# A change to a kernel

A Trainium2 kernel in raw Bass. Each change is traced through the code before it is run; then its result is given, and at the end why.

## The inputs

From the reference program:

~~~python
kernel_name = 'mk_gnn_resnorm_d1_gnn_r64_60270e'
_drawn_inputs = setup_inputs
def setup_inputs(seed: int=0):
    np.random.seed(seed)
    _w = jnp.asarray
    def _rec_inputs():
        import jax
        import jax.numpy as jnp
        _gk = jax.random.key(seed)
        x = -0.000202 + 1 * jax.random.normal(jax.random.fold_in(_gk, 1), (50000, 128), jnp.float32)
        src = jax.random.randint(jax.random.fold_in(_gk, 2), (12500,), 0, 50000, jnp.int32)
        dst = jnp.minimum((50000 * jax.random.uniform(jax.random.fold_in(_gk, 3), (12500,)) ** 2.0).astype(jnp.int32), 49999)
        _o = jnp.argsort(dst, stable=True)
        src = src[_o]
        dst = dst[_o]
        edge_attr_128 = -5.16925e-05 + 1.00005 * jax.random.normal(jax.random.fold_in(_gk, 11), (12500, 128), jnp.float32)
        return (x, src, dst, edge_attr_128)
    x, src, dst, edge_attr_128 = _rec_inputs()
    def _L0_gnn_setup():
        import jax, jax.numpy as jnp
        import numpy as np
        N_NODES = 50000
        N_EDGES = 12500
        X_DIM = 128
        HID = 128
        IN_CH = X_DIM + HID
        OUT_CH = 128
        key = jax.random.key(seed)
        ks = jax.random.split(key, 10)
        x = jax.random.normal(ks[0], (N_NODES, X_DIM), dtype=jnp.float32)
        edge_index = jax.random.randint(ks[1], (2, N_EDGES), 0, N_NODES, dtype=jnp.int64)
        edge_attr = jax.random.normal(ks[2], (N_EDGES, HID), dtype=jnp.float32)
        def lin(k, fan_in, fan_out):
            k1, k2 = jax.random.split(k)
            bound = 1.0 / np.sqrt(fan_in)
            W = jax.random.uniform(k1, (fan_in, fan_out), minval=-bound, maxval=bound, dtype=jnp.float32)
            b = jax.random.uniform(k2, (fan_out,), minval=-bound, maxval=bound, dtype=jnp.float32)
            return (W, b)
        W0, b0 = lin(ks[3], IN_CH, HID)
        W2, b2 = lin(ks[4], HID, HID)
        W3, b3 = lin(ks[5], HID, OUT_CH)
        return {'x': x, 'edge_index': edge_index, 'edge_attr': edge_attr, 'W0': W0, 'b0': b0, 'W2': W2, 'b2': b2, 'W3': W3, 'b3': b3}
    _L0_gnn_all = _L0_gnn_setup()
    _L0_gnn_in = {k: v for k, v in _L0_gnn_all.items() if k in ('W0', 'b0', 'W2', 'b2', 'W3', 'b3')}
    del _L0_gnn_all
    return {'x': x, 'src': src, 'dst': dst, 'edge_attr_128': edge_attr_128, 'L0_gnn_W0': _L0_gnn_in['W0'], 'L0_gnn_b0': _L0_gnn_in['b0'], 'L0_gnn_W2': _L0_gnn_in['W2'], 'L0_gnn_b2': _L0_gnn_in['b2'], 'L0_gnn_W3': _L0_gnn_in['W3'], 'L0_gnn_b3': _L0_gnn_in['b3']}
def setup_inputs(seed=0):
    import zlib
    import numpy as np
    out = dict(_drawn_inputs(seed))
    spreads = {}
    factors = {'L0_gnn_b0': 5.114}
    for name, (base, spread) in spreads.items():
        noise = np.random.default_rng([zlib.crc32(name.encode()), seed]).standard_normal(out[name].shape)
        drawn = base * np.exp(spread * noise) if base else spread * noise
        out[name] = jnp.asarray(drawn.astype(out[name].dtype))
    for name, factor in factors.items():
        out[name] = (out[name] * factor).astype(out[name].dtype)
    return out
~~~

## The kernel

This version passes the check below. Parts that the changes do not touch are left out, as marked.

~~~python
from contextlib import ExitStack
import concourse.bass as bass
from concourse import mybir
ALU = mybir.AluOpType
ACT = mybir.ActivationFunctionType
AX_X = mybir.AxisListType.X
F32 = mybir.dt.float32
BF16 = mybir.dt.bfloat16
I32 = mybir.dt.int32
P = 128
J = 4
EPS = 1e-5
SKIP = 65536.0
ID_BITS = 14
KEY_MASK = 65535
SIGN = 31
TOP = 2 ** 30
PAD = 2.0 ** 127
def gnn_resnorm(nc, x, src, attr, W0, b0, W2, b2, W3, b3, x_items, pairs, word_rows, key_rows, out):
    N, F = x.shape
    E = src.shape[0]
    EP = 125
    EC = E // EP
    assert F == P and E == EP * EC and EC % J == 0 and EC <= P
    assert N <= KEY_MASK and N < SKIP and E <= 2 ** ID_BITS and E < P * P
    ROWS = J * P
    COLS = J * EP
    ND = -(-N // ROWS)
    NE = EC // J
    WORD_ROWS = -(-E // P)
    ROW_BITS = 9
    assert ROWS == 1 << ROW_BITS
    SLOTS = 4
    SUM_SLOTS = 3
    AHEAD = 3
    Z = 3
    H = 3
    X = 7
    ROOT_SLOTS = 2
    DENSE_BETWEEN = 2
    ITEMS = [("dense", d) for d in range(ND - DENSE_BETWEEN * (NE - 1))]
    for g in range(NE):
        ITEMS.append(("edge", g))
        if g < NE - 1:
            ITEMS += [("dense", len(ITEMS) - g - 1 + n) for n in range(DENSE_BETWEEN)]
    LAST = len(ITEMS)
    ITEMS.append(("last", 0))
    NI = len(ITEMS)
    DENSE_AT = [c for c in range(NI) if ITEMS[c][0] == "dense"]
    EDGE_AT = [c for c in range(NI) if ITEMS[c][0] == "edge"]
    assert [ITEMS[c][1] for c in DENSE_AT] == list(range(ND)) and [ITEMS[c][1] for c in EDGE_AT] == list(range(NE))
    ALONE = 6
    ROOTS = [(c, c + 1) for c in range(0, NI - ALONE, 2)] + [(c,) for c in range(NI - ALONE, NI)]
    ROOT_OF = [r for r in range(len(ROOTS)) for c in ROOTS[r]]
    assert [c for items in ROOTS for c in items] == list(range(NI))
    LOG = 7
    def distances(k, low, high):
        return [1 << b for b in reversed(range(k)) if low <= b < high]
    first = sum(([("flip", k - 1, 0)] * (k > 1) + [("compare", k, d) for d in distances(k, 0, LOG)]
                 for k in range(1, LOG + 1)), [])
    GROUP = 4
    GROUPS = [first[n:n + GROUP] for n in range(0, len(first), GROUP)]
    TURNED = []
    for k in range(LOG + 1, 2 * LOG + 1):
        for run_of in ([("flip", k - 1, 0)] + [("compare", k, d >> LOG) for d in distances(k, LOG, 2 * LOG)],
                       [("take", k, 0)] + [("compare", k, d) for d in distances(k, 0, LOG)]):
            TURNED.append(len(GROUPS))
            half = len(run_of) if len(run_of) <= GROUP else -(-len(run_of) // 2)
            GROUPS += [run_of[n:n + half] for n in range(0, len(run_of), half)]
    DONE = [1]
    for group in GROUPS:
        DONE.append(DONE[-1] + len(group))
    NET_AT = [1]
    for group in GROUPS:
        NET_AT.append((NET_AT[-1] + len(group)) % 2)
    OUT_STEP = [c + 7 if len(ROOTS[ROOT_OF[c]]) == 2 else c + 6 for c in range(NI)]
    SORT_AT = 1
    KEY_AT = SORT_AT + len(GROUPS)
    TURN_AT = KEY_AT + 3
    SHIFT_AT = KEY_AT
    MASK_LEAD = 3
    PAIR_X = {2 + 3 * g // 2: g for g in range(NE)}
    PAIR_ATTR = {2 + g: g for g in range(NE)}
    SUM_LEAD = 2
    SUM_AT = [EDGE_AT[g] - SUM_LEAD - (g == NE - 1) for g in range(NE)]
    SUMS = {SUM_AT[g]: g for g in range(NE)}
    END_AT = SUM_AT[-1] + 1
    STEPS_END = NI + 7
    FUSED_FROM = 8
    FUSED_TO = TURN_AT + 6
    WARM_UP = 6
    PROMPT = min(d for d in range(ND) if OUT_STEP[DENSE_AT[d]] > DENSE_AT[ND - 1 - AHEAD])
    assert max(PAIR_X) + 4 < min(SUMS) and TURN_AT + 4 < min(SUMS) - MASK_LEAD
    assert SUM_AT[-1] > EDGE_AT[-2] - 1 and END_AT + 2 == EDGE_AT[-1] and EDGE_AT[-1] + 1 == LAST
    with ExitStack() as ctx:
        def sb(name, shape, dt=F32):
            return ctx.enter_context(nc.sbuf_tensor(name, shape, dt))
        def psum(name):
            return ctx.enter_context(nc.psum_tensor(name, [P, J * P], F32))
        def sem(name):
            return ctx.enter_context(nc.semaphore(name))
        side_ps = psum("side_ps")
        l1_ps = [psum(f"l1_ps{k}") for k in range(2)]
        l2_ps = [psum(f"l2_ps{k}") for k in range(2)]
        z_ps = [psum(f"z_ps{k}") for k in range(Z)]
        w0x = sb("w0x", [P, P])
        w0e = sb("w0e", [P, P])
        w2 = sb("w2", [P, P])
        w3 = sb("w3", [P, P])
        w3c = sb("w3c", [P, P])
        b_in = sb("b_in", [P, 3])
        w3_sum = sb("w3_sum", [P, 1])
        w3_mean = sb("w3_mean", [P, 1])
        minus_one = sb("minus_one", [P, 1])
        bias_x = sb("bias_x", [P, 1])
        bias1 = sb("bias1", [P, 1])
        neg_b0 = sb("neg_b0", [P, 1])
        b0_plus = sb("b0_plus", [P, 1])
        neg_bias1 = sb("neg_bias1", [P, 1])
        bias2 = sb("bias2", [P, 1])
        neg_bias2 = sb("neg_bias2", [P, 1])
        bias_rest = sb("bias_rest", [P, 1])
        bias_low = sb("bias_low", [P, 1], BF16)
        bias_parts = sb("bias_parts", [P, 3])
        bias_rows = sb("bias_rows", [P, P], BF16)
        ones_row = sb("ones_row", [P, J * P], BF16)
        eps = sb("eps", [P, 1])
        diff_i = sb("diff_i", [P, P], I32)
        diff = sb("diff", [P, P])
        prow_i = sb("prow_i", [P, 1], I32)
        prow_f = sb("prow_f", [P, 1])
        ident = sb("ident", [P, P])
        center = sb("center", [P, P])
        zeros = sb("zeros", [P, P])
        next_row = sb("next_row", [P, P])
        first_row = sb("first_row", [P, P])
        last_row = sb("last_row", [P, P])
        word_i = sb("word_i", [P, P], I32)
        edge_id = sb("edge_id", [P, EC], I32)
        word_half = sb("word_half", [P, P], I32)
        flips = sb("flips", [P, LOG + 2, P], I32)
        src_i = sb("src_i", [P, EC], I32)
        src_high = sb("src_high", [P, EC], I32)
        net = sb("net", [P, 2, P])
        words = sb("words", [P, EP])
        keyA_i = sb("keyA_i", [P, EP], I32)
        keyA = sb("keyA", [P, EP])
        key_i = sb("key_i", [P, EC], I32)
        key = sb("key", [P, EC])
        edge_i = sb("edge_i", [P, EC], I32)
        dup = sb("dup", [P, 2, EP])
        target = sb("target", [P, EP])
        target_i = sb("target_i", [P, EC], I32)
        end_next = sb("end_next", [P, 1])
        end_before = sb("end_before", [P, 1])
        end_dup = sb("end_dup", [P, 1])
        end_target = sb("end_target", [P, 1])
        end_i = sb("end_i", [P, 2], I32)
        firsts = sb("firsts", [P, EC])
        ends = sb("ends", [P, EC])
        goes_on = sb("goes_on", [P, EC])
        stops = sb("stops", [P, EC])
        end_mask = sb("end_mask", [P, EC])
        keyB = sb("keyB", [P, SLOTS, COLS])
        same = sb("same", [P, 2 * J, EP])
        x_early = sb("x_early", [P, SLOTS, J, P])
        pair_edge = sb("pair_edge", [P, EC, 2 * P])
        dense_need = sb("dense_need", [P, EC], I32)
# ... lines 169 to 271 left out
        def at_least(eng, semaphore, value):
            if value > 0:
                eng.wait_ge(semaphore, value)
        def got(g):
            return 16 * J * (g // SLOTS + 1)
        def is_dense(c):
            return ITEMS[c][0] == "dense"
        def item_in(c):
            return 0 <= c < NI
        def is_edge(c):
            return ITEMS[c][0] == "edge"
        def blocks(c):
            return 1 if c == LAST else J
        def rows(c):
            return P if is_dense(c) else EC if c == LAST else EP
        def cols(c):
            return blocks(c) * rows(c)
        def root_cols(r):
            return (P, 2 * J) if len(ROOTS[r]) == 2 else (rows(ROOTS[r][0]), blocks(ROOTS[r][0]))
        def root_at(c):
            return J * ROOTS[ROOT_OF[c]].index(c)
        def fused(s):
            return FUSED_FROM <= s < KEY_AT and s % 2 == 0 or KEY_AT <= s < FUSED_TO
        def spared(s):
            return s < KEY_AT and not fused(s)
        def below_count(c):
            return sum(spared(n + 1) for n in range(c + 1))
        def run(parts, beside):
            beside = list(beside)
            for part in parts:
                part()
                if beside:
                    beside.pop(0)()
            for part in beside:
                part()
        block = ctx.enter_context(nc.Block())
        @block.sync
        def _(sp):
# ... lines 310 to 313 left out
            def rows_of(ap, d):
                first = N - ROWS if d == ND - 1 else d * ROWS
                return ap[first:first + ROWS, :].rearrange("(p j) f -> p (j f)", p=P)
            def load(d):
                if d >= SLOTS:
                    sp.wait_ge(xT_ready, d - SLOTS + 1)
                sp.dma_start(x_sb[:, d % SLOTS, :], x_items[d * P:(d + 1) * P, :]).then_inc(x_loaded[d % SLOTS], 16)
            def store(d):
                sp.wait_ge(o_ready, DENSE_AT[d] + 1)
                if d == ND - 1:
                    sp.wait_ge(stored[(d - 1) % SLOTS], 16 * ((d - 1) // SLOTS + 1))
                sp.dma_start(rows_of(out, d), o_sb[:, d % SLOTS, :]).then_inc(stored[d % SLOTS], 16)
            def confirm(d):
                sp.wait_ge(stored[d % SLOTS], 16 * (d // SLOTS + 1))
                sp.sem_inc(dense_out, 1)
                confirmed[0] = d
            confirmed = [-1]
            def pair_x(g):
                k = g % SLOTS
                sp.wait_ge(x_fetched[k], 16 * J * (g // SLOTS + 1))
                sp.dma_start(pairs.rearrange("(p c) f -> p c f", p=EP)[:, J * g:J * g + J, 0:P],
                             x_early[0:EP, k, :, :]).then_inc(x_paired[k], 16)
            def pair_attr(g):
                last = min(E, ROWS * (g + 1))
                sp.dma_start(pairs[ROWS * g:last, P:2 * P], attr[ROWS * g:last, :]).then_inc(attr_paired, 16)
            def load_keys(g):
                k = g % SLOTS
                at_least(sp, same_ready, J * (g - SLOTS + 1))
                sp.dma_start(keyB[:, k, :],
                             key_rows[g * COLS:g * COLS + COLS].rearrange("(a e) -> a e", a=1).to_broadcast([P, COLS]))\
                    .then_inc(keyB_loaded[k], 16)
# ... lines 345 to 347 left out
            for c in range(STEPS_END):
# ... lines 349 to 351 left out
                if c == KEY_AT + 1:
                    sp.wait_ge(words_stored, 16)
                    sp.dma_start(words[0:EC, :], word_rows[0:E].rearrange("(c e) -> c e", e=EP)).then_inc(words_loaded, 16)
                if item_in(c) and is_dense(c) and ITEMS[c][1] + AHEAD < ND:
                    load(ITEMS[c][1] + AHEAD)
                if item_in(c - 7) and is_dense(c - 7):
                    d = ITEMS[c - 7][1]
                    store(d)
                    if d >= PROMPT:
# ... lines 361 to 366 left out
                if c in PAIR_X:
                    pair_x(PAIR_X[c])
                if c == TURN_AT + 1:
                    sp.wait_ge(keyA_ready, 1)
                    sp.dma_start(key_rows.rearrange("(c e) -> c e", e=EP), keyA[0:EC, :]).then_inc(keys_stored, 16)
                if c == TURN_AT + 3:
                    sp.wait_ge(keys_stored, 16)
                    for g in range(SLOTS):
                        load_keys(g)
                if c in SUMS and SUMS[c] + SLOTS < NE:
                    load_keys(SUMS[c] + SLOTS)
        @block.gpsimd
        def _(pool):
# ... lines 380 to 385 left out
            def fetch_x(g):
                k = g % SLOTS
                at_least(pool, x_paired[k], 16 * (g // SLOTS))
                for j in range(J):
                    nc.gpsimd.indirect_dma_start(
                        out=x_early[0:EP, k, j, :], out_offset=None, in_=x[:, :],
                        in_offset=bass.IndirectOffsetOnAxis(ap=src_i[0:EP, J * g + j:J * g + j + 1], axis=0),
                    ).then_inc(x_fetched[k], 16)
            def gather(g):
                k = g % SLOTS
                if g >= SLOTS:
                    pool.wait_ge(pair_got[k], got(g - SLOTS))
                for c in range(J * g, J * g + J):
                    nc.gpsimd.indirect_dma_start(
                        out=pair_edge[0:EP, c, :], out_offset=None, in_=pairs[:, :],
                        in_offset=bass.IndirectOffsetOnAxis(ap=edge_i[0:EP, c:c + 1], axis=0),
                    ).then_inc(pair_got[k], 16)
            def may_scatter(c):
                need = pool.value_load(dense_need[0:1, c:c + 1], min_val=1, max_val=ND)
                pool.wait_ge(dense_out, need)
                pool.sem_inc(scatter_on, 1)
            def scatter_out(g):
                pool.wait_ge(o_ready, EDGE_AT[g] + 1)
                for c in range(J * g, J * g + J):
                    if g >= NE - 2:
                        may_scatter(c)
                    elif c == J * g:
                        may_scatter(J * g + J - 1)
                    nc.gpsimd.indirect_dma_start(
                        out=out[:, :], out_offset=bass.IndirectOffsetOnAxis(ap=target_i[0:EP, c:c + 1], axis=0),
                        in_=pair_edge[0:EP, c, 0:P], in_offset=None, bounds_check=N - 1, oob_is_err=False,
                    ).then_inc(scattered, 16)
            pool.wait_ge(src_loaded, 16)
            for g in range(NE):
                fetch_x(g)
            for k in range(SLOTS):
                pool.wait_ge(x_paired[k], 16 * len(range(k, NE, SLOTS)))
            pool.wait_ge(attr_paired, 16 * NE)
            pool.wait_ge(edge_ready, 1)
            for g in range(NE):
                gather(g)
            pool.wait_ge(ends_ready, 1)
# ... lines 428 to 431 left out
            pool.wait_ge(target_ready, 1)
            for g in range(NE):
                scatter_out(g)
            pool.wait_ge(dense_out, ND)
            pool.wait_ge(o_ready, LAST + 1)
            nc.gpsimd.indirect_dma_start(
# ... lines 438 to 442 left out
        def _(pe):
            T = nc.tensor
            def warm_up():
                pe.wait_ge(zeros_made, 1)
                for k in range(WARM_UP):
                    T.matmul(z_ps[2][:, 0:P], zeros[:], zeros[:], start=True, stop=True)
            def bias2_product():
                pe.wait_ge(w2_loaded, 16)
                T.matmul(z_ps[0][:, 0:1], w2[:], minus_one[:], start=True, stop=True).then_inc(setup_mm, 1)
            def bias_x_products():
                pe.wait_ge(b_loaded, 16 * 3)
                pe.wait_ge(w3c_ready, 1)
                T.matmul(z_ps[1][:, 0:1], center[:], b_in[:, 2:3], start=True, stop=False)
                T.matmul(z_ps[1][:, 0:1], w3c[:], minus_one[:], start=False, stop=True).then_inc(setup_mm, 1)
            def bias1_product():
                pe.wait_ge(bias_x_ready, 1)
                T.matmul(z_ps[2][:, 0:1], w0x[:], bias_x[:], start=True, stop=True)
            def turn_b0():
                pe.wait_ge(parts_split, 1)
                T.transpose(z_ps[2][0:3, P:2 * P], bias_parts[:], ident[:]).then_inc(setup_mm, 1)
            def turn_net(n):
                pe.wait_ge(net_done, DONE[TURNED[n]])
                T.transpose(side_ps[:, (n % 2) * P:(n % 2 + 1) * P], net[:, NET_AT[TURNED[n]], :], ident[:])\
                    .then_inc(net_turned, 1)
            def turn_words():
                pe.wait_ge(words_loaded, 16)
                T.transpose(side_ps[0:EP, P:P + EC], words[0:EC, :], ident[0:EC, 0:EC]).then_inc(words_turned, 1)
            def row_keys():
                pe.wait_ge(keyA_ready, 2)
                T.matmul(side_ps[0:EC, 3 * P:3 * P + 1], next_row[0:EC, 0:EC], end_next[0:EC, :], start=True, stop=True)
                pe.wait_ge(key_ready, 1)
                T.matmul(side_ps[:, 0:EC], first_row[0:EP, :], key[0:EP, :], start=True, stop=True)
                T.matmul(side_ps[:, P:P + EC], last_row[0:EP, :], key[0:EP, :], start=True, stop=True).then_inc(key_mm, 1)
            def turn_target():
                pe.wait_ge(target_known, 1)
                pe.wait_ge(ends_ready, 1)
                T.transpose(side_ps[0:EP, 2 * P:2 * P + EC], target[0:EC, :], ident[0:EC, 0:EC]).then_inc(target_turned, 1)
            def turn_shift():
                pe.wait_ge(shift_split, 1)
                pe.wait_ge(target_ready, 1)
                T.transpose(side_ps[0:3, 0:P], shift_parts[:], ident[:]).then_inc(shift_turned, 1)
            def spread_shift():
                pe.wait_ge(shift_ready, 1)
                T.matmul(side_ps[0:EP, P:2 * P], ones_row[0:3, 0:EP], shift_rows[0:3, :], start=True, stop=True)\
                    .then_inc(shift_spread, 1)
            def sums(g):
                def some(half):
                    def do():
                        if half == 0:
                            pe.wait_ge(pair_got[g % SLOTS], got(g))
                            at_least(pe, sum_ready, g)
                        for j in range(2 * half, 2 * half + 2):
                            c = J * g + j
                            pe.wait_ge(same_ready, c + 1)
                            T.matmul(side_ps[:, j * EP:(j + 1) * EP], pair_edge[0:EP, c, P:2 * P], same[0:EP, c % (2 * J), :],
                                     start=True, stop=True).then_inc(same_free, 1)
                    return do
                if g == 0:
                    pe.wait_ge(target_ready, 1)
                    pe.wait_ge(shift_ready, 2)
                else:
                    pe.wait_ge(edge_xT_ready, g)
                return [some(0), some(1)]
            def turn_last():
                pe.wait_ge(last_ready, 1)
                T.transpose(side_ps[0:EC, 0:P], lastT[:], ident[:]).then_inc(last_turned, 1)
            def end_sums():
                pe.wait_ge(edge_xT_ready, NE)
                T.matmul(side_ps[:, P:P + EC], last_sum[0:EC, :], end_mask[0:EC, :], start=True, stop=True)\
                    .then_inc(end_sum_mm, 1)
            def add_bias(ps, n, done):
                T.matmul(ps, bias_rows[0:3, :], ones_row[0:3, 0:n], start=False, stop=True).then_inc(done, 1)
            def layer1(s, c):
                n = cols(c)
                d = ITEMS[c][1]
                if is_dense(c):
                    pe.wait_ge(x_loaded[d % SLOTS], 16 * (d // SLOTS + 1))
                    x_in = x_sb[:, d % SLOTS, :]
                else:
                    pe.wait_ge(edge_xT_ready, NE + 1 if c == LAST else d + 1)
                    x_in = xT[:, c % X, 0:n]
                at_least(pe, h1_ready, c - 1)
                ps = l1_ps[c % 2][:, 0:n]
                alone = is_dense(c) and not fused(s)
                mm = T.matmul(ps, w0x[:], x_in, start=True, stop=alone)
                if alone:
                    mm.then_inc(l1_ready, 1)
                elif is_dense(c):
                    add_bias(ps, n, l1_ready)
                elif c == LAST:
                    pe.wait_ge(end_sum_ready, 1)
                    T.matmul(ps, w0e[:], end_sumT[:, :], start=False, stop=True).then_inc(l1_ready, 1)
                else:
                    g = ITEMS[c][1]
                    pe.wait_ge(sum_ready, g + 1)
                    T.matmul(ps, w0e[:], sumT[:, g % SUM_SLOTS, 0:n], start=False, stop=True).then_inc(l1_ready, 1)
            def turn(c):
                q = rows(c)
                if c == LAST:
                    pe.wait_ge(x_end_loaded, 16)
                else:
                    pe.wait_ge(pair_got[ITEMS[c][1] % SLOTS], got(ITEMS[c][1]))
                if c == LAST:
                    pe.wait_ge(end_sum_ready, 1)
                elif c == EDGE_AT[-1]:
                    pe.wait_ge(last_sum_ready, 1)
                else:
                    pe.wait_ge(sum_ready, ITEMS[c][1] + 1)
                for j in range(blocks(c)):
                    rows_in = x_end[0:q, :] if c == LAST else pair_edge[0:q, J * ITEMS[c][1] + j, 0:P]
                    mm = T.transpose(side_ps[:, j * q:(j + 1) * q], rows_in, ident[0:q, 0:q])
                mm.then_inc(turn_ready, 1)
            def layer2(c):
                n = cols(c)
                pe.wait_ge(h1_ready, c + 1)
                at_least(pe, h2_ready, c - 1)
                T.matmul(l2_ps[c % 2][:, 0:n], w2[:], h1[:, c % H, 0:n], start=True, stop=True).then_inc(l2_ready, 1)
            def layer3(c):
                q = rows(c)
                pe.wait_ge(h2_ready, c + 1)
                if is_dense(c):
                    pe.wait_ge(xT_ready, ITEMS[c][1] + 1)
                at_least(pe, o_ready, c - Z + 1)
                if ITEMS[c][0] == "edge":
                    pe.wait_ge(z_seeded, ITEMS[c][1] + 1)
                for j in range(blocks(c)):
                    z = z_ps[c % Z][0:q, j * P:(j + 1) * P]
                    if ITEMS[c][0] != "edge":
                        T.matmul(z, xT[:, c % X, j * q:(j + 1) * q], center[:], start=j == 0, stop=False, skip_group_check=True)
                    mm = T.matmul(z, h2[:, c % H, j * q:(j + 1) * q], w3c[:], start=False, stop=True, skip_group_check=True)
                mm.then_inc(z_ready, 1)
            warm_up()
            pe.wait_ge(w0x_loaded, 16)
            for c in range(STEPS_END):
                if c == 7:
                    pe.wait_ge(consts_made, 5)
                    pe.wait_ge(bias_rows_ready, 1)
                if c == EDGE_AT[0]:
                    pe.wait_ge(w0e_loaded, 16)
                parts = []
                if item_in(c - 1):
                    parts.append(lambda: layer1(c, c - 1))
                if item_in(c + 1) and not is_dense(c + 1):
                    parts.append(lambda: turn(c + 1))
                if item_in(c - 3):
                    parts.append(lambda: layer2(c - 3))
                if item_in(c - 5):
                    parts.append(lambda: layer3(c - 5))
                beside = []
                if c == 1:
                    beside = [bias2_product]
                elif c == 2:
                    beside = [bias_x_products, lambda: None, bias1_product]
                elif c == 5:
                    beside = [lambda: None, turn_b0]
                elif c - SORT_AT in TURNED:
                    beside = [lambda: None, lambda: None, lambda: turn_net(TURNED.index(c - SORT_AT))]
                elif c == TURN_AT:
                    beside = [lambda: None, lambda: None, turn_words]
                elif c == TURN_AT + 1:
                    beside = [lambda: None, lambda: None, row_keys]
                elif c == TURN_AT + 3:
                    beside = [lambda: None, lambda: None, turn_target]
                elif c == TURN_AT + 4:
                    beside = [lambda: None, lambda: None, turn_shift]
                elif c == TURN_AT + 5:
                    beside = [lambda: None, lambda: None, spread_shift]
                elif c in SUMS:
                    beside = sums(SUMS[c])
                elif c == END_AT:
                    beside = [lambda: None, turn_last]
                elif c == EDGE_AT[-1] - 1:
                    beside = [lambda: None, lambda: None, lambda: None, end_sums]
                run(parts, beside)
        @block.scalar
        def _(act):
            A = nc.scalar
            def copy_sums(g):
                n = COLS
                act.wait_ge(same_free, J * (g + 1))
                at_least(act, l1_ready, EDGE_AT[g - SUM_SLOTS] + 1 if g >= SUM_SLOTS else 0)
                at_least(act, parts_ready, g - SUM_SLOTS + 1)
                A.copy(sumT[:, g % SUM_SLOTS, 0:n], side_ps[:, 0:n]).then_inc(sum_ready, 1)
            def turned(c):
                n = cols(c)
                if is_dense(c):
                    d = ITEMS[c][1]
                    act.wait_ge(x_loaded[d % SLOTS], 16 * (d // SLOTS + 1))
                    if c == 0:
                        act.wait_ge(bias_x_ready, 1)
                    turned_x = x_sb[:, d % SLOTS, :]
                else:
                    act.wait_ge(turn_ready, NE + 1 if c == LAST else ITEMS[c][1] + 1)
                    turned_x = side_ps[:, 0:n]
                A.activation(xT[:, c % X, 0:n], turned_x, ACT.Identity, bias=bias_x[:, 0:1])\
                    .then_inc(xT_ready if is_dense(c) else edge_xT_ready, 1)
            def exp(c, ps, ready, bias, e, done):
                n = cols(c)
                act.wait_ge(ready, c + 1)
                A.activation(e[:, c % 2, 0:n], ps[:, 0:n], ACT.Exp, bias=bias[:, 0:1]).then_inc(done, 1)
            def below(c, ps):
                act.wait_ge(l1_ready, c + 1)
                A.activation(e1[:, c % 2, :], ps[:, :], ACT.Relu, bias=neg_b0[:, 0:1], scale=-1.0).then_inc(below_ready, 1)
            def exp_below(c):
                act.wait_ge(below_ready, below_count(c))
                A.activation(e1[:, c % 2, :], e1[:, c % 2, :], ACT.Exp, scale=-1.0).then_inc(exp1_ready, 1)
            def above(c, ps, used, bias, h, done):
                n = cols(c)
                act.wait_ge(used, c - H + 1)
                A.activation(h[:, c % H, 0:n], ps[:, 0:n], ACT.Relu, bias=bias[:, 0:1]).then_inc(done, 1)
            def squares(c):
                q = rows(c)
                b = blocks(c)
                r = ROOT_OF[c]
                at = root_at(c)
                act.wait_ge(z_ready, c + 1)
                if len(ROOTS[r]) == 1:
                    act.wait_ge(rstd_ready, r - ROOT_SLOTS + 1)
                for j in range(b):
                    t = A.activation(sq[0:q, c % 2, j, :], z_ps[c % Z][0:q, j * P:(j + 1) * P], ACT.Square,
                                     scale=float(P) ** -0.5, accum_out=ssq[0:q, r % ROOT_SLOTS, at + j:at + j + 1])
                t.then_inc(ssq_ready, 1)
                if c == ROOTS[r][-1]:
                    q, n = root_cols(r)
                    y = seed[0:q, r % ROOT_SLOTS, 0:n]
                    act.wait_ge(ssq_ready, c + 1)
                    A.activation(y, ssq[0:q, r % ROOT_SLOTS, 0:n], ACT.Ln, bias=eps[0:q, 0:1]).then_inc(log_ready, 1)
                    act.wait_ge(log_ready, r + 1)
                    A.activation(y, y, ACT.Exp, scale=-0.5).then_inc(seed_ready, 1)
            act.dma_start(x_sb[:, 0, :], x_items[0:P, :]).then_inc(x_loaded[0], 16)
            act.dma_start(w2[:], W2[:, :]).then_inc(w2_loaded, 16)
            act.dma_start(w3[:], W3[:, :]).then_inc(w3_loaded, 16)
            A.preload_act_table_set("natural_log_exp_and_others")
            act.wait_ge(b_loaded, 16 * 3)
            for c in range(STEPS_END):
                if c == 2:
                    act.wait_ge(bias2_ready, 1)
                if c == 1:
                    act.wait_ge(neg_b0_ready, 1)
                if c == EDGE_AT[0] + 1:
                    act.wait_ge(bias_rows_ready, 1)
                parts = []
                if item_in(c - 1):
                    bias = bias1 if not is_dense(c - 1) else minus_one if fused(c) else b_in
                    if spared(c):
                        parts.append(lambda: below(c - 1, l1_ps[(c - 1) % 2]))
                    else:
                        parts.append(lambda: exp(c - 1, l1_ps[(c - 1) % 2], l1_ready, bias, e1, exp1_ready))
                    if is_edge(c - 1):
                        parts.append(lambda: above(c - 1, l1_ps[(c - 1) % 2], l2_ready, bias1, h1, above1_ready))
                copies = [] if c == 1 else [0, 1] if c == 2 else [c - 1] if item_in(c - 1) and is_dense(c - 1) else []
                if item_in(c + 1) and not is_dense(c + 1):
                    copies.append(c + 1)
                for n in copies:
                    parts.append(lambda n=n: turned(n))
                if item_in(c - 1) and spared(c):
                    parts.append(lambda: exp_below(c - 1))
                if item_in(c - 3):
                    parts.append(lambda: exp(c - 3, l2_ps[(c - 3) % 2], l2_ready, bias2, e2, exp2_ready))
                    if is_edge(c - 3):
                        parts.append(lambda: above(c - 3, l2_ps[(c - 3) % 2], z_ready, bias2, h2, above2_ready))
                if c in SUMS:
                    parts.append(lambda: copy_sums(SUMS[c]))
                if item_in(c - 5):
                    parts.append(lambda: squares(c - 5))
                run(parts, [])
        @block.vector
        def _(dve):
            chain = [0]
            def link(ins):
                chain[0] += 1
                ins.then_inc(dve_chain, 1)
                dve.wait_ge(dve_chain, chain[0])
            V = nc.vector
            def constants():
                V.memset(zeros[:], 0.0)
                V.memset(minus_one[:], -1.0).then_inc(zeros_made, 1)
                V.memset(eps[:], EPS)
                V.memset(ssq[:], 1.0)
                V.memset(net[:, 0, :], PAD)
                dve.wait_ge(consts_made, 2)
                V.tensor_copy(prow_f[:], prow_i[:])
                link(V.tensor_copy(diff[:], diff_i[:]))
                V.tensor_scalar(ident[:], diff[:], 0.0, None, ALU.is_equal)
                link(V.tensor_scalar(center[:], diff[:], 0.0, -1.0 / P, ALU.is_equal, ALU.add))
            def row_constants():
                V.memset(dup[:], 0.0)
                V.tensor_scalar(next_row[:], diff[:], 1.0, None, ALU.is_equal)
                V.tensor_scalar(first_row[:], zeros[:], prow_f[:, 0:1], 0.0, ALU.add, ALU.is_equal)
                V.tensor_scalar(last_row[:], zeros[:], prow_f[:, 0:1], float(EP - 1), ALU.add, ALU.is_equal)
            def center_w3():
                dve.wait_ge(w3_loaded, 16)
                link(V.reduce_sum(w3_sum[:], w3[:], AX_X))
                link(V.tensor_scalar(w3_mean[:], w3_sum[:], 1.0 / P, None, ALU.mult))
                V.tensor_scalar(w3c[:], w3[:], w3_mean[:, 0:1], None, ALU.subtract).then_inc(w3c_ready, 1)
            def make_neg_b0():
                dve.wait_ge(b_loaded, 16 * 3)
                V.tensor_scalar(neg_b0[:], b_in[:, 0:1], -1.0, None, ALU.mult).then_inc(neg_b0_ready, 1)
                V.tensor_scalar(b0_plus[:], b_in[:, 0:1], 1.0, None, ALU.add)
                link(V.tensor_scalar(bias_rest[:], b_in[:, 0:1], 1.0, None, ALU.add))
            def make_bias2():
                dve.wait_ge(setup_mm, 1)
                link(V.tensor_scalar(bias2[:], z_ps[0][:, 0:1], b_in[:, 1:2], None, ALU.add))
                V.tensor_scalar(neg_bias2[:], bias2[:], -1.0, None, ALU.mult).then_inc(bias2_ready, 1)
            def make_bias_x():
                dve.wait_ge(setup_mm, 2)
                V.tensor_copy(bias_x[:], z_ps[1][:, 0:1]).then_inc(bias_x_ready, 1)
            def split_b0(part):
                link(V.tensor_copy(bias_low[:], bias_rest[:]))
                if part < 2:
                    link(V.tensor_copy(bias_parts[:, part:part + 1], bias_low[:]))
                    link(V.tensor_tensor(bias_rest[:], bias_rest[:], bias_parts[:, part:part + 1], ALU.subtract))
                else:
                    V.tensor_copy(bias_parts[:, part:part + 1], bias_low[:]).then_inc(parts_split, 1)
            def split_shift(part):
                if part == 0:
                    link(V.tensor_copy(shift_rest[:], bias_x[:]))
                link(V.tensor_copy(shift_low[:], shift_rest[:]))
                if part < 2:
                    link(V.tensor_copy(shift_parts[:, part:part + 1], shift_low[:]))
                    link(V.tensor_tensor(shift_rest[:], shift_rest[:], shift_parts[:, part:part + 1], ALU.subtract))
                else:
                    V.tensor_copy(shift_parts[:, part:part + 1], shift_low[:]).then_inc(shift_split, 1)
            def keep_shift():
                dve.wait_ge(shift_turned, 1)
                V.tensor_copy(shift_rows[0:3, :], side_ps[0:3, 0:P]).then_inc(shift_ready, 1)
            def keep_spread():
                dve.wait_ge(shift_spread, 1)
                V.tensor_copy(shift_all[0:EP, :], side_ps[0:EP, P:2 * P]).then_inc(shift_ready, 1)
            def seed_z(c):
                g = ITEMS[c][1]
                dve.wait_ge(means_ready, g + 1)
                dve.wait_ge(shift_ready, 2)
                dve.wait_ge(o_ready, c - Z + 1)
                for j in range(J):
                    t = V.scalar_tensor_tensor(out=z_ps[c % Z][0:EP, j * P:(j + 1) * P], in0=pair_edge[0:EP, J * g + j, 0:P],
                                               scalar=neg_mean[0:EP, g % 2, j:j + 1], in1=shift_all[0:EP, :],
                                               op0=ALU.add, op1=ALU.add)
                t.then_inc(z_seeded, 1)
            def make_bias1():
                dve.wait_ge(setup_mm, 3)
                link(V.tensor_tensor(bias1[:], b_in[:, 0:1], z_ps[2][:, 0:1], ALU.subtract))
                V.tensor_scalar(neg_bias1[:], bias1[:], -1.0, None, ALU.mult)
                V.tensor_copy(bias_rows[0:3, :], z_ps[2][0:3, P:2 * P]).then_inc(bias_rows_ready, 1)
# ... lines 787 to 799 left out
            def make_flips():
                for k in range(LOG):
                    last = V.tensor_scalar(flips[:, k, :], word_half[:], k, SIGN, ALU.logical_shift_right, ALU.logical_shift_left)
                link(last)
            def sort_group(n):
                half = [NET_AT[n]]
                done = [DONE[n]]
                def one(m):
                    op, k, d = GROUPS[n][m]
                    to = net[:, 1 - half[0], :]
                    if m == 0 and n in TURNED:
                        t = TURNED.index(n)
                        dve.wait_ge(net_turned, t + 1)
# ... lines 813 to 830 left out
                def some(first, last):
                    def do():
                        for m in range(first, min(last, len(GROUPS[n]))):
                            one(m)
                    return do
# ... lines 836 to 864 left out
            def run_ends():
# ... lines 866 to 871 left out
                V.tensor_copy(end_i[0:EC, 1:2], end_target[0:EC, :])
                V.tensor_scalar(all_need[0:1, :], ends[0:1, :], float(N - ROWS), float(ND), ALU.is_ge, ALU.mult)
                link(V.tensor_copy(dense_need[0:1, :], ends[0:1, :]))
                link(V.tensor_scalar(dense_need[0:1, :], dense_need[0:1, :], ROW_BITS, None, ALU.logical_shift_right))
                link(V.tensor_scalar(dense_need[0:1, :], dense_need[0:1, :], 1, ND, ALU.add, ALU.min))
                V.tensor_tensor(dense_need[0:1, :], dense_need[0:1, :], all_need[0:1, :], ALU.max).then_inc(ends_ready, 1)
            def keep_target():
                dve.wait_ge(target_turned, 1)
                V.tensor_copy(target_i[0:EP, :], side_ps[0:EP, 2 * P:2 * P + EC]).then_inc(target_ready, 1)
            def masks(g):
                def one(j):
                    def do():
                        c = J * g + j
                        if j == 0:
                            dve.wait_ge(keyB_loaded[g % SLOTS], 16 * (g // SLOTS + 1))
                        at_least(dve, same_free, c + 1 - 2 * J)
                        V.tensor_scalar(same[0:EP, c % (2 * J), :], keyB[0:EP, g % SLOTS, EP * j:EP * j + EP],
                                        key[0:EP, c:c + 1], None, ALU.is_equal).then_inc(same_ready, 1)
                    return do
                return [one(j) for j in range(J)]
            def keep_parts(g):
                dve.wait_ge(sum_ready, g + 1)
                spans = sumT[:, g % SUM_SLOTS, :].rearrange("p (j q) -> p j q", q=EP)
                V.tensor_copy(end_parts[:, J * g:J * g + J, :], spans[:, :, 0:EP:EP - 1]).then_inc(parts_ready, 1)
            def last_parts():
                dve.wait_ge(parts_ready, NE)
                V.tensor_copy(lastT[:, EC - 1:EC], end_parts[:, EC - 1:EC, 1])
                link(V.tensor_tensor(tails[:, 1:EC], end_parts[:, 1:EC, 0], goes_on[:, 1:EC], ALU.mult))
                V.tensor_tensor(lastT[:, 0:EC - 1], end_parts[:, 0:EC - 1, 1], tails[:, 1:EC], ALU.add).then_inc(last_ready, 1)
            def keep_last():
                dve.wait_ge(last_turned, 1)
                V.tensor_copy(last_sum[0:EC, :], side_ps[0:EC, 0:P]).then_inc(last_sum_ready, 1)
            def keep_end_sums():
                dve.wait_ge(end_sum_mm, 1)
                V.tensor_copy(end_sumT[:], side_ps[:, P:P + EC]).then_inc(end_sum_ready, 1)
            def elu_above(c, ps):
                dve.wait_ge(exp1_ready, c + 1)
                V.scalar_tensor_tensor(out=h1[:, c % H, :], in0=ps[:, :], scalar=b0_plus[:, 0:1], in1=e1[:, c % 2, :],
                                       op0=ALU.add, op1=ALU.max).then_inc(h1_ready, 1)
            def elu_joined(c, e, exp_ready, h, above_ready, done):
                n = cols(c)
                dve.wait_ge(exp_ready, c + 1)
                dve.wait_ge(above_ready, ITEMS[c][1] + 1)
                V.scalar_tensor_tensor(out=h[:, c % H, 0:n], in0=e[:, c % 2, 0:n], scalar=1.0, in1=h[:, c % H, 0:n],
                                       op0=ALU.min, op1=ALU.add).then_inc(done, 1)
            def elu(add_first, c, ps, bias, neg_bias, e, exp_ready, min_ready, h, done):
                n = cols(c)
                dve.wait_ge(exp_ready, c + 1)
                if add_first:
                    V.scalar_tensor_tensor(out=h[:, c % H, 0:n], in0=e[:, c % 2, 0:n], scalar=1.0, in1=ps[:, 0:n],
                                           op0=ALU.min, op1=ALU.max).then_inc(done, 1)
                    return
                mins[min_ready] = mins.get(min_ready, 0) + 1
                V.tensor_scalar(e[:, c % 2, 0:n], e[:, c % 2, 0:n], 1.0, bias[:, 0:1], ALU.min, ALU.add).then_inc(min_ready, 1)
                dve.wait_ge(min_ready, mins[min_ready])
                V.scalar_tensor_tensor(out=h[:, c % H, 0:n], in0=ps[:, 0:n], scalar=neg_bias[:, 0:1],
                                       in1=e[:, c % 2, 0:n], op0=ALU.max, op1=ALU.add).then_inc(done, 1)
            mins = {}
            def root(r):
                q, n = root_cols(r)
                y, t = seed[0:q, r % ROOT_SLOTS, 0:n], newton[0:q, r % 2, 0:n]
                dve.wait_ge(seed_ready, r + 1)
                V.scalar_tensor_tensor(out=t, in0=y, scalar=-0.5, in1=y, op0=ALU.mult, op1=ALU.mult).then_inc(newton_step, 1)
                dve.wait_ge(newton_step, 2 * r + 1)
                V.scalar_tensor_tensor(out=t, in0=ssq[0:q, r % ROOT_SLOTS, 0:n], scalar=EPS, in1=t, op0=ALU.add, op1=ALU.mult)\
                    .then_inc(newton_step, 1)
                dve.wait_ge(newton_step, 2 * r + 2)
                V.scalar_tensor_tensor(out=rstd[0:q, r % 2, 0:n], in0=t, scalar=1.5, in1=y, op0=ALU.add, op1=ALU.mult)\
                    .then_inc(rstd_ready, 1)
            def take_means(g):
                dve.wait_ge(pair_got[g % SLOTS], got(g))
                at_least(dve, z_seeded, g - 1)
                link(V.reduce_sum(neg_mean[0:EP, g % 2, :], pair_edge[0:EP, J * g:J * g + J, 0:P], AX_X))
                V.tensor_scalar(neg_mean[0:EP, g % 2, :], neg_mean[0:EP, g % 2, :], -1.0 / P, None, ALU.mult).then_inc(means_ready, 1)
            def normalise(c):
                q = rows(c)
                b = blocks(c)
                kind, n = ITEMS[c]
                r = ROOT_OF[c]
                at = root_at(c)
                dve.wait_ge(rstd_ready, r + 1)
                if kind == "dense":
                    at_least(dve, stored[n % SLOTS], 16 * (n // SLOTS))
                    rows_out = o_sb[:, n % SLOTS, :].rearrange("p (j f) -> p j f", j=J)
                elif kind == "edge":
                    rows_out = pair_edge[0:EP, J * n:J * n + J, 0:P]
                else:
                    rows_out = x_end[0:EC, :].rearrange("p (j f) -> p j f", j=1)
                V.tensor_tensor(rows_out, z_ps[c % Z][0:q, 0:b * P].rearrange("p (j f) -> p j f", j=b),
                                rstd[0:q, r % 2, at:at + b].rearrange("p (j a) -> p j a", a=1).to_broadcast([q, b, P]),
                                ALU.mult).then_inc(o_ready, 1)
            constants()
            pack()
            make_neg_b0()
            make_flips()
            center_w3()
            make_bias2()
            for c in range(STEPS_END):
                def first_layer():
                    if item_in(c - 1):
                        bias, neg_bias = (b_in, neg_b0) if is_dense(c - 1) else (bias1, neg_bias1)
                        if is_edge(c - 1):
                            elu_joined(c - 1, e1, exp1_ready, h1, above1_ready, h1_ready)
                        elif spared(c):
                            elu_above(c - 1, l1_ps[(c - 1) % 2])
                        else:
                            elu(fused(c), c - 1, l1_ps[(c - 1) % 2], bias, neg_bias, e1, exp1_ready, min1_ready, h1, h1_ready)
                def second_layer():
                    if item_in(c - 3) and is_edge(c - 3):
                        elu_joined(c - 3, e2, exp2_ready, h2, above2_ready, h2_ready)
                    elif item_in(c - 3):
                        elu(False, c - 3, l2_ps[(c - 3) % 2], bias2, neg_bias2, e2, exp2_ready, min2_ready, h2, h2_ready)
                def scale():
                    if item_in(c - 6) and ROOTS[ROOT_OF[c - 6]][1:] == (c - 6,):
                        root(ROOT_OF[c - 6])
                def output():
                    for n in range(NI):
                        if OUT_STEP[n] == c:
                            if len(ROOTS[ROOT_OF[n]]) == 1:
                                root(ROOT_OF[n])
                            normalise(n)
                beside = []
                if SORT_AT <= c < KEY_AT:
                    beside = [lambda: None] * (c - SORT_AT in TURNED) + sort_group(c - SORT_AT)
                elif c == TURN_AT:
                    beside = [lambda: None, lambda: None, lambda: None, sorted_keys]
                elif c == TURN_AT + 1:
                    beside = [lambda: None, lambda: None, lambda: None, targets]
                elif c == TURN_AT + 2:
                    beside = [lambda: None, lambda: None, lambda: None, run_ends]
                elif c == TURN_AT + 3:
                    beside = [lambda: None, lambda: None, lambda: None, keep_target]
                elif SHIFT_AT <= c < SHIFT_AT + 3:
                    beside = [lambda: None, lambda: None, lambda: None, lambda: split_shift(c - SHIFT_AT)]
                elif c == TURN_AT + 4:
                    beside = [lambda: None, lambda: None, lambda: None, keep_shift]
                elif c == TURN_AT + 5:
                    beside = [lambda: None, lambda: None, lambda: None, keep_spread]
                elif c + MASK_LEAD in SUMS:
                    beside = masks(SUMS[c + MASK_LEAD])
                elif c == END_AT:
                    beside = [last_parts, lambda: None, lambda: None, keep_last]
                elif c == EDGE_AT[-1] - 1:
                    beside = [lambda: None, lambda: None, lambda: None, keep_end_sums]
                parts = [scale, first_layer, output, second_layer]
                if c == 1:
                    parts = [make_bias_x, first_layer, lambda: split_b0(0), second_layer]
                elif c in (2, 3):
                    parts = [lambda: split_b0(c - 1), first_layer, output, second_layer]
                elif c == 6:
                    parts = [scale, first_layer, make_bias1, second_layer]
                elif c == KEY_AT:
                    parts = [scale, first_layer, output, second_layer, row_constants]
                run(parts, beside)
                if item_in(c - 4) and is_edge(c - 4):
                    seed_z(c - 4)
                if item_in(c - 3) and ITEMS[c - 3][0] == "edge":
                    take_means(ITEMS[c - 3][1])
                if c in SUMS:
                    keep_parts(SUMS[c])
_INS = ['x', 'src', 'edge_attr_128', 'L0_gnn_W0', 'L0_gnn_b0', 'L0_gnn_W2', 'L0_gnn_b2', 'L0_gnn_W3', 'L0_gnn_b3']
def kernel(**inputs):
    import numpy as _np
    import concourse.bacc as _bacc
    from concourse import mybir as _mybir
    from concourse.bass_utils import run_bass_kernel_spmd as _run
    nc = _bacc.Bacc("TRN2", target_bir_lowering=False, num_devices=1)
    arrays, args = {}, []
    for name in _INS:
        a = _np.ascontiguousarray(inputs[name])
        arrays[f"in_{name}_dram"] = a
        args.append(nc.dram_tensor(f"in_{name}_dram", a.shape, _mybir.dt.from_np(a.dtype), kind="ExternalInput").ap())
    x_in = inputs['x']
    starts = [min(c * J * P, x_in.shape[0] - J * P) for c in range(-(-x_in.shape[0] // (J * P)))]
    turned = _np.concatenate([x_in[n:n + J * P].reshape(P, J, P).transpose(2, 1, 0).reshape(P, J * P) for n in starts])
    arrays["x_items_dram"] = _np.ascontiguousarray(turned)
    x_items = nc.dram_tensor("x_items_dram", turned.shape, _mybir.dt.from_np(turned.dtype), kind="ExternalInput").ap()
    edges = inputs['src'].shape[0]
    pairs = nc.dram_tensor("pairs_dram", (edges, 2 * P), _mybir.dt.float32, kind="Internal").ap()
    word_rows = nc.dram_tensor("word_rows_dram", (-(-edges // P) * P,), _mybir.dt.float32, kind="Internal").ap()
    key_rows = nc.dram_tensor("key_rows_dram", (edges,), _mybir.dt.float32, kind="Internal").ap()
    out = nc.dram_tensor("out_0_dram", inputs['x'].shape, _mybir.dt.float32, kind="ExternalOutput").ap()
    gnn_resnorm(nc, *args, x_items, pairs, word_rows, key_rows, out)
    r = _run(nc, [arrays], core_ids=[0])
    return r.results[0]["out_0_dram"]
~~~

## The check

Each version is built for the chip and then run in the instruction-level simulator with its race detector on. The run must end, and the outputs must be finite and agree with the reference within bounds. A version can fail by a data race, a semaphore race, a deadlock, NaN or inf, wrong values, a read of memory that it has not written, or a refusal by the build. The simulator fills memory that was never written with NaN and refuses most reads of bytes that still belong to an earlier tile. The race detector takes semaphore waits and drains, with what follows from them, as order. Queue order serves between TensorE's matmuls and transposes, except in the row-tile case below; on another engine it does not order a compute instruction's write after an earlier compute instruction's read, whatever the distance. It also counts as data races, when nothing orders them, two engines on one PSUM bank and 32-partition quadrant, reads included; two matmuls from different row tiles of one tiling mode into one bank and quadrant; and two Pool instructions in which different Q7 cores both read or both write the same 16 partitions, the cores being counted from each operand's start partition. A wait on an engine's compute instruction covers its earlier compute instructions. Most reads of SBUF or PSUM bytes last written under another tensor's name are refused, padding included.

## Change 1, to the kernel above

~~~diff
--- before.py
+++ after.py
@@ -38,13 +38,15 @@
     X = 7
     ROOT_SLOTS = 2
     DENSE_BETWEEN = 2
-    ITEMS = [("dense", d) for d in range(ND - DENSE_BETWEEN * (NE - 1))]
+    DENSE_AFTER = 2
+    ITEMS = [("dense", d) for d in range(ND - DENSE_BETWEEN * (NE - 1) - DENSE_AFTER)]
     for g in range(NE):
         ITEMS.append(("edge", g))
         if g < NE - 1:
             ITEMS += [("dense", len(ITEMS) - g - 1 + n) for n in range(DENSE_BETWEEN)]
     LAST = len(ITEMS)
     ITEMS.append(("last", 0))
+    ITEMS += [("dense", d) for d in range(ND - DENSE_AFTER, ND)]
     NI = len(ITEMS)
     DENSE_AT = [c for c in range(NI) if ITEMS[c][0] == "dense"]
     EDGE_AT = [c for c in range(NI) if ITEMS[c][0] == "edge"]
@@ -1022,9 +1024,9 @@
                     parts = [scale, first_layer, make_bias1, second_layer]
                 elif c == KEY_AT:
                     parts = [scale, first_layer, output, second_layer, row_constants]
+                if item_in(c - 4) and is_edge(c - 4):
+                    parts = [scale, first_layer, output, lambda: seed_z(c - 4), second_layer]
                 run(parts, beside)
-                if item_in(c - 4) and is_edge(c - 4):
-                    seed_z(c - 4)
                 if item_in(c - 3) and ITEMS[c - 3][0] == "edge":
                     take_means(ITEMS[c - 3][1])
                 if c in SUMS:
~~~

### Trace

1. Hunks in order.
   - Hunk 1 adds `DENSE_AFTER = 2`, shortens the leading dense run, and appends two dense items after `("last", 0)`. This moves EDGE_AT, SUM_AT, SUMS, END_AT, LAST and the steps of everything keyed to them: masks `same`, semaphores `same_ready`/`same_free`, `side_ps`, scatters.
   - Hunk 2 moves `seed_z(c - 4)` from after `run` to between `output` and `second_layer`. It touches `z_ps[c % 3]` and `z_seeded`.

2. Numbers. N=50000 gives ND=98. E=12500 gives EC=100 and NE=25. The leading dense run is 98-48-2 = 48 items (was 50). For g=0, `len(ITEMS) - g - 1 + n` is 49-0-1+n = 48, 49. The interleaved run ends at 95, then 96 and 97 follow the last item. EDGE_AT = 48, 51, ..., 120; LAST=121; NI=124. The list assertion on dense and edge order holds.

3. Sorting length. `first` holds 1+3+4+5+6+7+8 = 34 operations, so 9 groups. For k=8..14 the turned runs have sizes 2..8, giving 3+8=11 groups, and the `take` runs of 8 give 14. Total is 34, so KEY_AT=35 and TURN_AT=38.

4. Assertions. SUM_AT[0]=46 and max(PAIR_X)+4 = 42 < 46. TURN_AT+4 = 42 < 46-3 = 43 holds by one. SUM_AT[-1]=117 > 116, END_AT=118, 118+2=120, and 121==LAST. The builder's Python goes on.

5. Does seed_z now precede a wait it depends on? For edge 120 at step 124 it waits o_ready >= 118. Item 117 is the second of a pair, so its OUT_STEP is 124, and `output` stands before seed_z in `parts`. For edge 48 at step 52, o_ready >= 46 needs item 45, whose OUT_STEP is 52, also before. `means_ready` comes from take_means at the previous step. Closed by `parts = [scale, first_layer, output, lambda: seed_z(c - 4), second_layer]`.

6. Does the replaced `parts` erase a special list? The first edge step is 52, past 1, 2, 3, 6 and KEY_AT=35. At END_AT=118, c-4=114 is an edge. keep_last then follows seed_z and waits `last_turned`, which PE issues early in its step 118. No loss there.

7. Does the Vector chain of `elif` still reach every mask group? `elif c == TURN_AT + 5` is 43 and stands ahead of `elif c + MASK_LEAD in SUMS`. SUMS contains 46, so masks(0) is due at c=43, exactly that step. The earlier branch wins: `beside` becomes keep_spread and masks(0) is never emitted. Before the change SUM_AT[0] was 48 and masks(0) fell at 45, clear of it.

8. What follows on PE at step 46? `sums(0)` runs `pe.wait_ge(same_ready, c + 1)` for c=0..3 and reads `same[0:EP, 0..3, :]`. The Vector queue at step 46 emits masks(1), since SUM_AT[1]=49. Its c=4..7 write slots 4..7. `same_free` thresholds are 5-8 up to 8-8, never positive, so nothing blocks them; keyB slot 1 was loaded by the initial load_keys loop. They raise same_ready to 1..4. PE's waits therefore pass while slots 0..3 have no writer: the only printed write of `same` is in `one(j)`. The four matmuls take NaN-filled, never written bytes.

9. Later trips. masks(2) writes slots 0..3 only after same_free >= 1..4, that is after the bad reads, so no race. sums(1) waits 5..8, met by masks(2), and reads slots 4..7 correctly. At the end same_ready stops at 96 while sums(24) waits for 97..100: a certain hang, if the run came that far.

10. The trailing items. Item 97's store waits `stored` of item 96. Pool's scatters wait dense_out and o_ready. Dense items 122 and 123 wait on none of Pool's scatters, the end scatter included, so no new cycle is visible. Roots 118..123 are single as before. The hidden parts of pack, sort_group, sorted_keys, targets and run_ends are not judged; a fill of `same` there is not visible.

11. Weighing. The missing masks(0) is certain on every schedule. Its first consequence is the read of unwritten `same` slots at PE step 46; NaN in side_ps and sumT would be the next symptom, and the shortfall at 97 would hang the run only much later. The forecast is a failure by a read of never written memory.

Verdict before the run: it reads memory that it has not written, or goes out of bounds (chance of passing: 3 in 100).

### Result

The version read memory that it had not written, or went out of bounds.

~~~text
RuntimeError: Attempt to read data for sbuf tensor same (id: 65) accessed memory that's uninitialized
~~~

## Trying a fix

Step 7 found this fault: the uninitialized tensor `same` in the message lacks `masks(0)`, displaced at step 43 by `keep_spread`. The repair tried here emits both there. Extending that branch keeps the new item order; the `TURN_AT + 4` branch, at 42, loses no group.

~~~diff
--- before.py
+++ after.py
@@ -1009,5 +1009,5 @@
                     beside = [lambda: None, lambda: None, lambda: None, keep_shift]
                 elif c == TURN_AT + 5:
-                    beside = [lambda: None, lambda: None, lambda: None, keep_spread]
+                    beside = (masks(SUMS[c + MASK_LEAD]) if c + MASK_LEAD in SUMS else [lambda: None] * 3) + [keep_spread]
                 elif c + MASK_LEAD in SUMS:
                     beside = masks(SUMS[c + MASK_LEAD])
~~~

At step 43 `masks(0)` fills slots 0 to 3 and raises `same_ready` to 4, so `sums(0)` reads written masks and the final count reaches 100. `load_keys(0)` stands at SP step 41 and needs nothing from Vector step 43. `keep_spread` still follows `second_layer`. The remaining risk is a fault in the trailing dense items or the confirmations among the left-out lines, which the early stop hid; the printed waits show no cycle, so a pass is likely. Chance of passing: 87 in 100.

The patched version passed the check.

The pass confirms that Vector step 43 can carry both `masks(0)` and `keep_spread`, in the simulator only, since the patched version was not run on a chip. The patch cures the fault; the only wait it emits anew is the one on `keyB_loaded[0]` that belongs to `masks(0)`. It keeps both parts of the change; `keep_spread` now comes after four mask instructions in the Vector queue. The assertion `TURN_AT + 4 < min(SUMS) - MASK_LEAD` needs no mending, because the branch at `TURN_AT + 5` now emits any mask group due there.

## Why change 1 failed

The deciding rule comes from the code: one `elif` branch per step, and a counting semaphore that does not say which slot was filled. Before the change one free step, 44, lay between the last fixed branch at 43 and the first mask group at 45, though the assertion guarded only up to `TURN_AT + 4`. By the code a chip would be harmed too: it would sum through stale masks, then wait for ever in `sums(24)` (not run).

The trace in hindsight. The forecast was right, and by the real cause. Step 7 decided it, and step 8 followed the borrowed `same_ready` counts to the unwritten slots.

Recounted, and holding: 9+11+14=34 groups, SUM_AT[-1]=117, item 117's OUT_STEP 124, and 24·4=96 against 97.

The result settles step 10's doubt about a hidden fill of `same`: there was none before the read. The hang of step 9 was never reached in the failing version; the patched version issues 25·4=100 increments and ends. Its pass also supports steps 5 and 6 on the moved `seed_z`, and step 10 on the trailing items, in the simulator only.

To carry over. When a schedule constant moves steps that share one `elif` chain, compute every branch's step number and look for two on the same step. Check that the guarding assertion covers the last fixed branch, here TURN_AT + 5 rather than TURN_AT + 4, or that this branch also emits what else is due on its step.
